# A change to a kernel

A Trainium2 kernel in Tile for eight cores. Each change is traced through the code before it is run; then its result is given, and at the end why.

## The inputs

From the reference program:

~~~python
kernel_name = 'mk_adaln_ffn_d2_seqx_r4_bd82c9'
~~~

The reference program's inputs, by name, type and shape, before any split over the cores:

~~~text
x: bfloat16 [64, 64, 1024]
cond_128: bfloat16 [64, 128]
fside_S_0: bfloat16 [64]
L0_cond_weight: bfloat16 [64, 16, 9]
L0_cond_c_weight: bfloat16 [64, 128]
L0_ffn_W_base: bfloat16 [1024, 1024]
L0_ffn_b_base: bfloat16 [1024]
L0_ffn_W_router: bfloat16 [8, 1024]
L0_ffn_lora_A: bfloat16 [8, 16, 1024]
L0_ffn_lora_B: bfloat16 [8, 1024, 16]
L1_cond_W0: bfloat16 [128, 128]
L1_cond_b0: bfloat16 [128]
L1_cond_W1: bfloat16 [128, 128]
L1_cond_b1: bfloat16 [128]
L1_cond_W2: bfloat16 [128, 8]
L1_cond_b2: bfloat16 [8]
L1_cond_weight: bfloat16 [8, 64, 64, 1]
L1_cond_bias_k: bfloat16 [8, 64]
L1_ffn_W_base: bfloat16 [1024, 1024]
L1_ffn_b_base: bfloat16 [1024]
L1_ffn_W_gate: bfloat16 [8, 1024]
L1_ffn_W_thr: bfloat16 [1024]
L1_ffn_b_thr: bfloat16 [1]
L1_ffn_A_w: bfloat16 [8, 16, 1024]
L1_ffn_B_w: bfloat16 [8, 1024, 16]
~~~

## The kernel

This version passes the check below. Lines that stand in the diff are not repeated here, as marked.

~~~python
from concourse import mybir
import concourse.bass as bass
from contextlib import ExitStack
from concourse.libnrt import PhysicalAddress, get_dma_mask_from_physical, logical_to_physical_core_id
BF = mybir.dt.bfloat16
F32 = mybir.dt.float32
ALU = mybir.AluOpType
ACTF = mybir.ActivationFunctionType
AX = mybir.AxisListType
ALL = ("core_a", "core_b", "hbm")
P = 128
NS = 8
C = 64
# ... lines 14 to 19 stand in the diff
BIG = 3.0e38
CHUNKS = [(q, h * 512, 512) for q in range(2) for h in range(2)] + [(2, 0, 512), (2, 512, 256), (2, 768, 256)]
CHUNKS += [(3, h * 256, 256) for h in range(4)]
def input_shard_spec():
# ... lines 24 to 32 stand in the diff
        "L1_ffn_W_thr": (ALL,),
        "L1_ffn_A_w": (None, None, ALL),
        "L1_ffn_B_w": (None, ALL, None),
    }
def kernel(tc, ins, outs):
    nc = tc.nc
    out = outs[0]
    groups = [list(range(8))]
    x = ins["x"]
# ... lines 42 to 62 stand in the diff
        pad(0)
        zero = cp.tile([P, 256], BF, name="zero")
        nc.vector.memset(zero[:], 0.0)
        junk = cp.tile([P, 1], F32, name="junk")
        nc.scalar.activation(junk[:], zero[:, 0:1], ACTF.Gelu)
        def warm(n):
# ... lines 69 to 93 stand in the diff
            nc.gpsimd.affine_select(
                out=kmask[:], in_=kmask[:], compare_op=ALU.is_ge, fill=0.0, base=0,
                pattern=[[-8, 8]], channel_multiplier=1,
            )
            nc.gpsimd.affine_select(
# ... lines 99 to 116 stand in the diff
        wc0 = cp.tile([P, P], BF, name="wc0")
        wc1 = cp.tile([P, P], BF, name="wc1")
        wc2 = cp.tile([P, 8], BF, name="wc2")
        bc0 = cp.tile([P, 1], BF, name="bc0")
        bc1 = cp.tile([P, 1], BF, name="bc1")
        b2b = cp.tile([P, 8], BF, name="b2b")
        wk = cp.tile([P, 4, C], BF, name="wk")
# ... lines 124 to 324 stand in the diff
            nc.scalar.copy(attT[:], tat[:])
        def aggb_2():
            pab = pm.tile([P, NS * C], F32, name="mm")
            nc.tensor.matmul(pab[:], lhsT=attT[:], rhs=bkd[:].rearrange("p n o -> p (n o)"), start=True, stop=True)
            nc.scalar.copy(aggb[:], pab[:])
        prod = cp.tile([P, 4, C, 8], F32, name="prod")
        aggw = cp.tile([P, 4, C], F32, name="aggw")
        aggd = cp.tile([P, 4, 2, C], BF, name="aggd")
        def agg_prod(eng, q):
            eng.tensor_tensor(
                prod[:, q], wkT[:].rearrange("p k o -> p o k"),
                attP[:, q].unsqueeze(1).to_broadcast([P, C, 8]), op=ALU.mult,
            )
        def agg_sum(q):
            nc.vector.reduce_sum(aggw[:, q], prod[:, q], axis=AX.X)
            nc.vector.tensor_copy(aggd[0:C, q, 0, :], aggw[0:C, q])
            nc.vector.tensor_copy(aggd[C:P, q, 1, :], aggw[C:P, q])
# ... lines 342 to 361 stand in the diff
                nc.vector.tensor_scalar(nmx[:], m8[:, 0:1], -1.0, None, op0=ALU.mult)
                nc.scalar.activation(ex[:], lt, ACTF.Exp, bias=nmx[:])
                nc.vector.memset(m8[:, 2:8], BIG)
                mr = sp.tile([P, 8], F32, name="mr")
                nc.vector.match_replace(mr[:], m8[:], lt, BIG)
                nc.vector.scalar_tensor_tensor(
                    w[:], mr[:], BIG, ex[:], op0=ALU.is_ge, op1=ALU.mult, accum_out=ws[:]
                )
            else:
                es = sp.tile([P, 1], F32, name="es")
                ez = sp.tile([P, 1], F32, name="ez")
                nc.scalar.activation(ez[:], hp[:, P + 8:P + 9], ACTF.Exp, bias=nbth[:], scale=-1.0)
                nc.vector.reduce_max(nmx[:], lt, axis=AX.X, negate=True)
                nc.scalar.activation(ex[:], lt, ACTF.Exp, bias=nmx[:], accum_out=es[:])
                nc.vector.tensor_scalar(ez[:], ez[:], 1.0, 8.0, op0=ALU.add, op1=ALU.mult)
                nc.vector.reciprocal(ez[:], ez[:])
                between()
                nc.vector.tensor_tensor(es[:], es[:], ez[:], op=ALU.mult)
                nc.vector.scalar_tensor_tensor(
                    w[:], ex[:], es[:], zf8[:], op0=ALU.subtract, op1=ALU.max, accum_out=ws[:]
                )
                nc.vector.scalar_tensor_tensor(ws[:], ws[:], 0.0, ws[:], op0=ALU.is_equal, op1=ALU.add)
            rs = sp.tile([P, 1], F32, name="rs")
# ... lines 385 to 391 stand in the diff
        class Ffn:
            def __init__(self, layer, yt, pieces, evict):
                self.layer, self.yt, self.pieces, self.evict = layer, yt, pieces, evict
                self.accs = {}
            def down(self):
                self.hp = lora_a(self.layer, self.yt)
            def gate(self, *between):
                self.hw = gates(self.layer, self.hp, *between)
            def base(self, i, lo=0, hi=KB):
# ... lines 401 to 410 stand in the diff
                self.hT = sp.tile([P, P], BF, name="hT")
                nc.scalar.mul(self.hT[:], ht[:], 2.0)
# ... lines 413 to 420 stand in the diff
        x1 = [cp.tile([P, L], BF, name=f"x1_{q}") for q in range(4)]
# ... lines 422 to 432 stand in the diff
        def mix(q, lo=0, hi=KB, n=4):
            for k0 in range(lo, hi, n):
                pcv = pm.tile([P, 4, P], F32, name="mm")
                for b in range(n):
                    nc.tensor.matmul(
                        pcv[:, b, :], lhsT=x1[q][:, (k0 + b) * P:(k0 + b + 1) * P],
                        rhs=aggd[:, q].rearrange("p d o -> p (d o)"), start=True, stop=True,
                    )
                nc.vector.tensor_tensor(
                    y0[q][:, k0:k0 + n, :], pcv[:, 0:n, :],
                    aggb[:, q * P:(q + 1) * P].unsqueeze(1).to_broadcast([P, n, P]), op=ALU.add,
                )
        def layer1(q):
            def evict(acc, c0, n):
                for i, (cq, d0, m) in enumerate(CHUNKS):
                    if cq == q and c0 <= d0 < c0 + n:
# ... lines 449 to 462 stand in the diff
                mix(mixed)
# ... lines 464 to 470 stand in the diff
            f.finish(0)
            if nxt:
                nxt.down()
# ... lines 474 to 550 stand in the diff
            return logical_to_physical_core_id(chip + rank, arm.node_id_4, trn_type="TRN2")
        for arm in tc.SwitchCoreId([mybir.EngineType.Pool, mybir.EngineType.SP], n=256):
            me = arm.logical % 8
            root = phys(0, arm)
            if me == 0:
                cc.wait_entry_barrier(synchronizes=[land[0][:]])
                total = sum(get_dma_mask_from_physical(phys(r, arm), root).bit_count() for r in range(1, 8))
                for i, (q, c0, n) in enumerate(CHUNKS):
                    cc.wait_inc(cc.sems[i], total, acquire=[land[i][:]])
                    nc.sync.dma_start(out=outv[q, :, :, c0:c0 + n], in_=land[i][:])
            else:
                to = PhysicalAddress.from_phys(root, node_id=arm.node_id_4)
                mask = get_dma_mask_from_physical(phys(me, arm), root)
                for i in range(nch):
                    cc.remote_dma(
                        land[i][:, me, :], land[i][:, 0, :], remote_sem=cc.sems[i],
                        pid=to.pnc, routing_id=to.rid, dma_engine_mask=mask,
                    )
~~~

## The check

Each version is built for the chip and then run in the instruction-level simulator with its race detector on. The run must end, and the outputs must be finite and agree with the reference within bounds. A version can fail by a data race, a semaphore race, a deadlock, NaN or inf, wrong values, a read of memory that it has not written, or a refusal by the build. The simulator fills memory that was never written with NaN and refuses most reads of bytes that still belong to an earlier tile. Tile gives a tile its slot at its first write; tiles of one tag take their slots in the order in which the code first writes them, while other ready work may be reordered; a deadlock over slots is found when the kernel is built. The race detector takes semaphore waits and drains, with what follows from them, as order. Queue order serves between TensorE's matmuls and transposes, except in the row-tile case below; on another engine it does not order a compute instruction's write after an earlier compute instruction's read, whatever the distance. It also counts as data races, when nothing orders them, two engines on one PSUM bank and 32-partition quadrant, reads included; two matmuls from different row tiles of one tiling mode into one bank and quadrant; and two Pool instructions in which different Q7 cores both read or both write the same 16 partitions, the cores being counted from each operand's start partition. A wait on an engine's compute instruction covers its earlier compute instructions. Most reads of SBUF or PSUM bytes last written under another tensor's name are refused, padding included.

## Change 1, to the kernel above

~~~diff
--- before.py
+++ after.py
@@ -14,6 +14,9 @@
 L = 1024
 KB = 8
 XW = 1032
+NA = 17
+ND0 = KB * NA + L + P
+CUT0 = [0, KB * NA + 2 * P, KB * NA + 5 * P, ND0]
 PA = 652
 PB = 640
 GO = 140
@@ -24,9 +27,9 @@
     return {
         "x": (ALL, None, None),
         "cond_128": (ALL, None),
-        "L0_ffn_W_base": (None, ALL),
-        "L0_ffn_W_router": (None, ALL),
-        "L0_ffn_lora_A": (None, None, ALL),
+        "L0_ffn_W_base": (ALL, None),
+        "L0_ffn_W_router": (ALL, None),
+        "L0_ffn_lora_A": (ALL, None, None),
         "L0_ffn_lora_B": (None, ALL, None),
         "L1_ffn_W_base": (None, ALL),
         "L1_ffn_W_gate": (None, ALL),
@@ -42,21 +45,22 @@
     with (
         tc.sbuf_pool(name="const", bufs=1) as cp,
         tc.sbuf_pool(name="small", bufs=4) as sp,
-        tc.psum_pool(name="pm", bufs=5) as pm,
-        tc.psum_pool(name="ph", bufs=2) as ph,
+        tc.psum_pool(name="pm", bufs=6) as pm,
+        tc.psum_pool(name="ph", bufs=1) as ph,
         tc.psum_pool(name="pt", bufs=1) as pt,
         ExitStack() as stack,
     ):
-        wta = [cp.tile([P, KB, PA], BF, name=f"wta{i}") for i in range(2)]
-        wtb = [cp.tile([P, KB, PB], BF, name=f"wtb{i}") for i in range(2)]
+        w0 = [cp.tile([P, 8, b - a], BF, name=f"w0_{a}") for a, b in zip(CUT0, CUT0[1:])]
+        wta = cp.tile([P, KB, PA], BF, name="wta")
+        wtb = cp.tile([P, KB, PB], BF, name="wtb")
         land = [cp.tile([P, 8, n], BF, name=f"land{i}") for i, (_, _, n) in enumerate(CHUNKS)]
         nch = len(CHUNKS)
         cc = stack.enter_context(tc.collective(
-            replica_groups=groups, shared_outs=[*(t[:] for t in wta + wtb + land)], sems=nch + 4,
+            replica_groups=groups, shared_outs=[*(t[:] for t in w0 + [wta, wtb] + land)], sems=nch + 5,
         ))
         order = stack.enter_context(tc.manual_schedule())
         xx = [cp.tile([P, 2, XW], BF, name=f"xx{q}") for q in range(4)]
-        xs = [(xx[n // 2], n % 2) for n in range(NS)]
+        xr = cp.tile([P, 4, L], BF, name="xr")
         def pad(q):
             nc.vector.memset(xx[q][:, :, 0:4], 0.0)
             nc.vector.memset(xx[q][:, :, 1026:XW], 0.0)
@@ -69,25 +73,16 @@
             pw = ph.tile([P, 512], F32, name="h")
             for _ in range(n):
                 nc.tensor.matmul(pw[:, 0:256], lhsT=zero[:, 0:P], rhs=zero[:], start=True, stop=True)
-        warm(13)
-        for q in range(1, 4):
-            pad(q)
-        gmask = cp.tile([C, 4], BF, name="gmask")
-        nc.gpsimd.memset(gmask[:], 1.0)
-        nc.gpsimd.affine_select(
-            out=gmask[:], in_=gmask[:], compare_op=ALU.is_ge, fill=0.0, base=0,
-            pattern=[[-16, 4]], channel_multiplier=1,
-        )
-        nc.gpsimd.affine_select(
-            out=gmask[:], in_=gmask[:], compare_op=ALU.is_ge, fill=0.0, base=15,
-            pattern=[[16, 4]], channel_multiplier=-1,
-        )
+        warm(10)
+        pad(1)
         ident = cp.tile([P, P], BF, name="ident")
         nc.gpsimd.memset(ident[:], 1.0)
         nc.gpsimd.affine_select(
             out=ident[:], in_=ident[:], compare_op=ALU.is_equal, fill=0.0, base=0,
             pattern=[[-1, P]], channel_multiplier=1,
         )
+        ones = cp.tile([1, P], BF, name="ones")
+        nc.vector.memset(ones[:], 1.0)
         kmask = cp.tile([P, 8], BF, name="kmask")
         def build_kmask():
             nc.gpsimd.memset(kmask[:], 1.0)
@@ -99,18 +94,19 @@
                 out=kmask[:], in_=kmask[:], compare_op=ALU.is_ge, fill=0.0, base=7,
                 pattern=[[8, 8]], channel_multiplier=-1,
             )
-        def load_x(eng, q, up, s=slice(0, 2)):
-            lo, o = (C, 3) if up else (0, 4)
+        def load_x(eng, q, z):
             eng.dma_start(
-                out=xx[q][lo:lo + C, s, o:o + L], in_=x[2 * q + s.start:2 * q + s.stop].rearrange("n c l -> c n l")
-            )
-        def shift_x(copy, q):
-            copy(xx[q][C:P, :, 3:3 + L], xx[q][0:C, :, 4:4 + L])
+                out=xx[q][z:P:2, :, 4 - z:4 - z + L], in_=x[2 * q:2 * q + 2].rearrange("n c l -> c n l")
+            )
+        def load_r(q):
+            nc.sync.dma_start(out=xr[:, q, :], in_=x[2 * q:2 * q + 2].rearrange("n c l -> (n c) l"))
         cwn = cp.tile([C, 16, 9], BF, name="cwn")
-        wn = [cp.tile([P, 8, P], BF, name=f"wn{i}") for i in range(2)]
-        an = [cp.tile([P, P], BF, name=f"an{i}") for i in range(2)]
+        wn0 = cp.tile([P, L], BF, name="wn0")
+        an0 = cp.tile([NA, L], BF, name="an0")
+        wn1 = cp.tile([P, 8, P], BF, name="wn1")
+        an1 = cp.tile([P, P], BF, name="an1")
+        rn1 = cp.tile([9, P], BF, name="rn1")
         bn = [cp.tile([P, 8, 16], BF, name=f"bn{i}") for i in range(2)]
-        rn = [cp.tile([8 + i, P], BF, name=f"rn{i}") for i in range(2)]
         condn = cp.tile([NS, P], BF, name="condn")
         ccwn = cp.tile([C, P], BF, name="ccwn")
         fsb = cp.tile([P, C], BF, name="fsb")
@@ -124,201 +120,213 @@
         bk = cp.tile([P, C], BF, name="bk")
         nc.vector.memset(bk[:], 0.0)
         bth = cp.tile([P, 1], BF, name="bth")
+        brow = cp.tile([1, 2, L], BF, name="brow")
         bb = [cp.tile([P, L], BF, name=f"bb{i}") for i in range(2)]
-        nc.sync.dma_start(out=cwn[:], in_=ins["L0_cond_weight"][:, :, :])
-        load_x(nc.scalar, 0, True, slice(0, 1))
-        load_x(nc.sync, 0, False, slice(0, 1))
-        load_x(nc.scalar, 0, True, slice(1, 2))
-        load_x(nc.sync, 0, False, slice(1, 2))
-        nc.scalar.dma_start(out=wn[0][:], in_=ins["L0_ffn_W_base"].rearrange("(p b) d -> p b d", b=8))
-        load_x(nc.sync, 1, False)
-        load_x(nc.scalar, 1, True)
-        nc.sync.dma_start(out=an[0][:], in_=ins["L0_ffn_lora_A"].rearrange("e r d -> (e r) d"))
-        nc.scalar.dma_start(out=rn[0][:], in_=ins["L0_ffn_W_router"][:, :])
-        load_x(nc.sync, 2, False)
-        load_x(nc.sync, 3, False)
+        nc.sync.dma_start(out=wn0[:], in_=ins["L0_ffn_W_base"][:, :])
+        nc.scalar.dma_start(out=an0[0:16, :], in_=ins["L0_ffn_lora_A"].rearrange("e r d -> (e r) d"))
+        nc.sync.dma_start(out=an0[16:17, :], in_=ins["L0_ffn_W_router"][:, :])
+        nc.scalar.dma_start(out=cwn[:], in_=ins["L0_cond_weight"][:, :, :])
+        load_x(nc.sync, 0, 0)
+        load_x(nc.scalar, 0, 1)
+        load_x(nc.sync, 1, 0)
+        load_x(nc.sync, 1, 1)
         nc.sync.dma_start(out=bn[0][:], in_=ins["L0_ffn_lora_B"].rearrange("e o r -> o e r"))
-        wrep = cp.tile([C, 10, 4, 16], BF, name="wrep")
-        nc.vector.memset(wrep[:, 9], 0.0)
-        def fill_wrep(eng, k0, k1):
-            n = k1 - k0
-            eng.tensor_tensor(
-                wrep[:, k0:k1], cwn[:, :, k0:k1].rearrange("c i k -> c k i").unsqueeze(2).to_broadcast([C, n, 4, 16]),
-                gmask[:].unsqueeze(1).unsqueeze(3).to_broadcast([C, n, 4, 16]), op=ALU.mult,
-            )
-        fill_wrep(nc.vector, 0, 6)
-        fill_wrep(nc.gpsimd, 6, 9)
         nc.gpsimd.dma_start(out=condn[:], in_=ins["cond_128"][:, :])
         nc.gpsimd.dma_start(out=ccwn[:], in_=ins["L0_cond_c_weight"][:, :])
         nc.gpsimd.dma_start(out=fsb[:], in_=ins["fside_S_0"][:].partition_broadcast(P))
         nc.gpsimd.dma_start(out=wc0[:], in_=ins["L1_cond_W0"][:, :])
         nc.gpsimd.dma_start(out=bc0[:], in_=ins["L1_cond_b0"][:].rearrange("(p a) -> p a", a=1))
-        nc.gpsimd.dma_start(out=wc1[:], in_=ins["L1_cond_W1"][:, :])
-        nc.gpsimd.dma_start(out=bc1[:], in_=ins["L1_cond_b1"][:].rearrange("(p a) -> p a", a=1))
-        nc.gpsimd.dma_start(out=wc2[:], in_=ins["L1_cond_W2"][:, :])
-        nc.sync.dma_start(out=b2b[:], in_=ins["L1_cond_b2"][:].partition_broadcast(P))
-        nc.sync.dma_start(
-            out=wk[:], in_=ins["L1_cond_weight"].rearrange("(a k) o i z -> (k o) a (i z)", k=2)
-        )
-        nc.sync.dma_start(out=bk[0:8, :], in_=ins["L1_cond_bias_k"][:, :])
-        nc.sync.dma_start(out=bth[:], in_=ins["L1_ffn_b_thr"][:].partition_broadcast(P))
-        pay = [cp.tile([P, PA + PB], BF, name=f"pay{i}") for i in range(2)]
-        for i in range(2):
-            nc.vector.memset(pay[i][:, P + 8 + i:GO], 0.0)
-        def shard_w(i):
+        def gather(j, dst, src):
+            sem = cc.sems[nch + j]
+            inc = cc.remote_dma_broadcast_einops(dst[:], src, remote_sem=sem, repeat="R p f -> S p R f")
+            cc.wait_inc(sem, inc, acquire=[dst[:]])
+        pay0 = cp.tile([P, ND0], BF, name="pay0")
+        pay1 = cp.tile([P, PA + PB], BF, name="pay1")
+        nc.vector.memset(pay1[:, P + 9:GO], 0.0)
+        def gather0(j):
+            gather(j, w0[j], pay0[:, CUT0[j]:CUT0[j + 1]])
+        def strided(t, kb):
+            o = kb // 4 * 512 + 3 - kb % 4
+            return t[:, o:o + 509:4]
+        def shard_w0(kbs, copy):
+            tw = pm.tile([P, 8, P], BF, name="mm")
+            n = len(kbs)
+            for j, kb in enumerate(kbs):
+                nc.tensor.transpose(tw[:, j, :], strided(wn0, kb), ident[:])
+            o = KB * NA + kbs[0] * P
+            copy(pay0[:, o:o + n * P], tw[:, 0:n, :].rearrange("p a b -> p (a b)"))
+        def shard_a0():
+            ta = pt.tile([P, KB, NA + 1], BF, name="t")
+            for kb in range(KB):
+                nc.tensor.transpose(ta[:, kb, 0:NA], strided(an0, kb), ident[0:NA, 0:NA])
+            nc.vector.tensor_copy(pay0[:, 0:KB * NA].rearrange("p (k a) -> p k a", a=NA), ta[:, :, 0:NA])
+        def shard_b(i, dst):
+            tb = pt.tile([P, P], BF, name="t")
+            nc.tensor.transpose(tb[:], bn[i][:].rearrange("o e r -> o (e r)"), ident[:])
+            nc.vector.tensor_copy(dst, tb[:])
+        def shard_w1():
             tw = pm.tile([P, 8, P], BF, name="mm")
             for b in range(8):
-                nc.tensor.transpose(tw[:, b, :], wn[i][:, b, :], ident[:])
-            return tw
-        def shard_w_out(i, tw):
+                nc.tensor.transpose(tw[:, b, :], wn1[:, b, :], ident[:])
             for h in range(2):
                 c = GO + 512 * h
-                dst = pay[i][:, c:c + 512].rearrange("d (p b) -> d b p", b=8)
+                dst = pay1[:, c:c + 512].rearrange("d (p b) -> d b p", b=8)
                 nc.scalar.copy(dst, tw[:, :, 64 * h:64 * h + 64])
-        def shard_a(i):
-            nr = 8 + i
+        def shard_a1():
             ta = pt.tile([P, P + 16], BF, name="t")
-            nc.tensor.transpose(ta[:, 0:P], an[i][:], ident[:])
-            nc.tensor.transpose(ta[:, P:P + nr], rn[i][:], ident[0:nr, 0:nr])
-            nc.vector.tensor_copy(pay[i][:, 0:P + nr], ta[:, 0:P + nr])
-        def shard_b(i):
-            tb = pt.tile([P, P], BF, name="t")
-            nc.tensor.transpose(tb[:], bn[i][:].rearrange("o e r -> o (e r)"), ident[:])
-            nc.vector.tensor_copy(pay[i][:, PA + 512:PA + PB], tb[:])
-        def gather(i, part):
-            dst = (wta, wtb)[part][i]
-            src = pay[i][:, 0:PA] if part == 0 else pay[i][:, PA:PA + PB]
-            sem = cc.sems[nch + 2 * i + part]
-            inc = cc.remote_dma_broadcast_einops(dst[:], src, remote_sem=sem, repeat="R p f -> S p R f")
-            cc.wait_inc(sem, inc, acquire=[dst[:]])
-        tcw = pt.tile([P, 5, C], BF, name="t")
-        for m in range(5):
-            nc.tensor.transpose(
-                tcw[:, m, :], wrep[:, 2 * m:2 * m + 2].rearrange("c k g i -> c (k g i)"), ident[0:C, 0:C]
-            )
-        cw = cp.tile([P, 5, C], BF, name="cw")
-        nc.vector.tensor_copy(cw[:], tcw[:])
-        y0 = [cp.tile([P, KB, P], BF, name=f"y0_{q}") for q in range(4)]
+            nc.tensor.transpose(ta[:, 0:P], an1[:], ident[:])
+            nc.tensor.transpose(ta[:, P:P + 9], rn1[:], ident[0:9, 0:9])
+            nc.vector.tensor_copy(pay1[:, 0:P + 9], ta[:, 0:P + 9])
+        cwd = cp.tile([C, 10, 16, 2], BF, name="cwd")
+        nc.vector.memset(cwd[:], 0.0)
+        cw = cp.tile([P, 14, 16], BF, name="cw")
+        nc.vector.memset(cw[:], 0.0)
+        shard_w0([0, 1], nc.vector.tensor_copy)
+        shard_a0()
+        shard_w0([2, 3, 4], nc.scalar.copy)
+        shard_w0([5, 6, 7], nc.scalar.copy)
+        gather0(0)
+        for z in range(2):
+            nc.vector.tensor_copy(cwd[:, 1 - z:10 - z, :, z], cwn[:].rearrange("c i k -> c k i"))
+        gather0(1)
+        warm(2)
+        tcw = ph.tile([P, 10, 16], F32, name="h")
+        for a in range(10):
+            for g in range(4):
+                nc.tensor.matmul(
+                    tcw[32 * g:32 * g + 32, a, :], lhsT=cwd[:, a].rearrange("c i z -> c (i z)"),
+                    rhs=ident[0:C, 16 * g:16 * g + 16], start=True, stop=True,
+                )
+        nc.vector.tensor_copy(cw[:, 2:12, :], tcw[:])
         sbc = cp.tile([P, NS * C], F32, name="sbc")
-        def conv(q, hb):
-            pcv = pm.tile([P, 4, P], F32, name="mm")
-            for s, b in ((s, b) for s in range(2) for b in range(4)):
-                kb = hb * 4 + b
-                t, j = xs[2 * q + s]
-                if True:
-                    for m in range(5):
-                        o = kb * P + 2 * m
-                        nc.tensor.matmul(
-                            pcv[:, b, s * C:(s + 1) * C], lhsT=t[:, j, o:o + P], rhs=cw[:, m, :],
-                            start=(m == 0), stop=(m == 4),
-                        )
-            return pcv
-        def conv_out(q, hb, pcv):
-            nc.vector.tensor_tensor(
-                y0[q][:, hb * 4:hb * 4 + 4, :], pcv[:],
-                sbc[:, q * P:(q + 1) * P].unsqueeze(1).to_broadcast([P, 4, P]), op=ALU.add,
-            )
-        warm(2)
-        c00 = conv(0, 0)
-        shard_w_out(0, shard_w(0))
-        c01 = conv(0, 1)
-        tct = ph.tile([P, 80], BF, name="h")
+        tct = pt.tile([P, 80], BF, name="t")
         nc.tensor.transpose(tct[:, 0:8], condn[:], ident[0:8, 0:8])
         nc.tensor.transpose(tct[:, 8:72], ccwn[:], ident[0:C, 0:C])
         ct = cp.tile([P, 72], BF, name="ct")
         nc.vector.tensor_copy(ct[:], tct[:, 0:72])
         condT, ccwT = ct[:, 0:8], ct[:, 8:72]
-        shift_x(nc.vector.tensor_copy, 2)
-        c10 = conv(1, 0)
-        shard_a(0)
-        gather(0, 0)
         ps = ph.tile([P, NS, C], F32, name="h")
         for n in range(NS):
             nc.tensor.matmul(ps[:, n, :], lhsT=ct[:, n:n + 1].to_broadcast([P, P]), rhs=ccwT, start=True, stop=True)
         nc.vector.tensor_tensor(
             sbc[:].rearrange("p (n c) -> p n c", c=C), ps[:], fsb[:].unsqueeze(1).to_broadcast([P, NS, C]), op=ALU.add
         )
-        conv_out(0, 0, c00)
-        conv_out(0, 1, c01)
-        conv_out(1, 0, c10)
-        nc.gpsimd.dma_start(out=bb[0][:], in_=ins["L0_ffn_b_base"][:].partition_broadcast(P))
-        nc.gpsimd.dma_start(out=wn[1][:], in_=ins["L1_ffn_W_base"].rearrange("(p b) d -> p b d", b=8))
-        nc.gpsimd.dma_start(out=an[1][:], in_=ins["L1_ffn_A_w"].rearrange("e r d -> (e r) d"))
-        nc.gpsimd.dma_start(out=rn[1][0:8, :], in_=ins["L1_ffn_W_gate"][:, :])
-        nc.gpsimd.dma_start(out=rn[1][8:9, :], in_=ins["L1_ffn_W_thr"][:].rearrange("(a c) -> a c", a=1))
+        y0 = [cp.tile([P, KB, P], BF, name=f"y0_{q}") for q in range(4)]
+        def conv(q):
+            pcv = [pm.tile([P, 2, 2, C], F32, name="mm") for _ in range(4)]
+            for s in range(2):
+                for h in range(2):
+                    for m in range(6):
+                        o = 512 * h + 2 * m
+                        for g in range(4):
+                            r = slice(32 * g, 32 * g + 32)
+                            nc.tensor.matmul(
+                                pcv[g][:, s, h, :], lhsT=xx[q][r, s, o:o + 509:4],
+                                rhs=cw[r, 2 * m:2 * m + 4, :].rearrange("p f c -> p (f c)"),
+                                start=(m == 0), stop=(m == 5),
+                            )
+            bias = sbc[:, q * P:(q + 1) * P].rearrange("p (s g c) -> p s g c", s=2, g=4)
+            dst = y0[q][:].rearrange("p k (s g c) -> p s k g c", s=2, g=4)
+            for g in range(4):
+                nc.vector.tensor_tensor(
+                    dst[:, :, :, g, :], pcv[g][:].rearrange("p s h (f c) -> p s (h f) c", c=16),
+                    bias[:, :, g, :].unsqueeze(2).to_broadcast([P, 2, KB, 16]), op=ALU.add,
+                )
+        conv(0)
+        conv(1)
+        shard_b(0, pay0[:, ND0 - P:ND0])
+        nc.gpsimd.dma_start(out=wc1[:], in_=ins["L1_cond_W1"][:, :])
+        nc.gpsimd.dma_start(out=bc1[:], in_=ins["L1_cond_b1"][:].rearrange("(p a) -> p a", a=1))
+        gather0(2)
+        pad(2)
+        pad(3)
+        load_r(0)
+        load_r(1)
+        load_x(nc.sync, 2, 0)
+        load_x(nc.sync, 2, 1)
+        nc.sync.dma_start(out=wn1[:], in_=ins["L1_ffn_W_base"].rearrange("(p b) d -> p b d", b=8))
+        nc.sync.dma_start(out=an1[:], in_=ins["L1_ffn_A_w"].rearrange("e r d -> (e r) d"))
+        nc.sync.dma_start(out=rn1[0:8, :], in_=ins["L1_ffn_W_gate"][:, :])
+        nc.sync.dma_start(out=rn1[8:9, :], in_=ins["L1_ffn_W_thr"][:].rearrange("(a c) -> a c", a=1))
+        nc.sync.dma_start(out=bn[1][:], in_=ins["L1_ffn_B_w"].rearrange("e o r -> o e r"))
+        load_r(2)
+        load_x(nc.sync, 3, 0)
+        load_x(nc.sync, 3, 1)
+        load_r(3)
+        for i in range(2):
+            nc.gpsimd.dma_start(out=brow[:, i, :], in_=ins[f"L{i}_ffn_b_base"][:].rearrange("(a l) -> a l", a=1))
+        nc.gpsimd.dma_start(out=wc2[:], in_=ins["L1_cond_W2"][:, :])
+        nc.gpsimd.dma_start(out=b2b[:], in_=ins["L1_cond_b2"][:].partition_broadcast(P))
+        nc.gpsimd.dma_start(
+            out=wk[:], in_=ins["L1_cond_weight"].rearrange("(a k) o i z -> (k o) a (i z)", k=2)
+        )
+        nc.gpsimd.dma_start(out=bk[0:8, :], in_=ins["L1_cond_bias_k"][:, :])
+        nc.gpsimd.dma_start(out=bth[:], in_=ins["L1_ffn_b_thr"][:].partition_broadcast(P))
         build_kmask()
-        c11 = conv(1, 1)
-        shard_b(0)
-        gather(0, 1)
-        nc.gpsimd.dma_start(out=bn[1][:], in_=ins["L1_ffn_B_w"].rearrange("e o r -> o e r"))
-        nc.gpsimd.dma_start(out=bb[1][:], in_=ins["L1_ffn_b_base"][:].partition_broadcast(P))
-        conv_out(1, 1, c11)
-        p1 = ph.tile([P, 8], F32, name="h")
-        nc.tensor.matmul(p1[:], lhsT=wc0[:], rhs=condT, start=True, stop=True)
+        def spread_bias(i):
+            for h in range(0, L, 512):
+                pb = pm.tile([P, 512], F32, name="mm")
+                nc.tensor.matmul(pb[:], lhsT=ones[:], rhs=brow[:, i, h:h + 512], start=True, stop=True)
+                nc.scalar.copy(bb[i][:, h:h + 512], pb[:])
+        def residual(eng, q):
+            eng.tensor_tensor(xr[:, q, :], xr[:, q, :], bb[0][:], op=ALU.add)
         h1 = cp.tile([P, 8], BF, name="h1")
-        nc.scalar.activation(h1[:], p1[:], ACTF.Gelu, bias=bc0[:])
-        shift_x(nc.scalar.copy, 3)
-        c20 = conv(2, 0)
-        conv_out(2, 0, c20)
-        p2 = ph.tile([P, 8], F32, name="h")
-        nc.tensor.matmul(p2[:], lhsT=wc1[:], rhs=h1[:], start=True, stop=True)
         h2 = cp.tile([P, 8], BF, name="h2")
-        nc.scalar.activation(h2[:], p2[:], ACTF.Gelu, bias=bc1[:])
-        c21 = conv(2, 1)
-        conv_out(2, 1, c21)
         wkd = cp.tile([P, 4, 2, C], BF, name="wkd")
         wkT = cp.tile([P, 8, C], BF, name="wkT")
-        nc.vector.tensor_copy(wkd[:], wk[:].unsqueeze(2).to_broadcast([P, 4, 2, C]))
-        p3 = ph.tile([P, 8, 8], F32, name="h")
-        for n in range(NS):
-            nc.tensor.matmul(p3[:, n, :], lhsT=h2[:, n:n + 1].to_broadcast([P, P]), rhs=wc2[:], start=True, stop=True)
         lg = cp.tile([P, 8, 8], F32, name="lg")
-        nc.vector.tensor_tensor(lg[:], p3[:], b2b[:].unsqueeze(1).to_broadcast([P, 8, 8]), op=ALU.add)
         lmx = cp.tile([P, 8], F32, name="lmx")
-        nc.vector.reduce_max(lmx[:], lg[:], axis=AX.X)
-        nc.vector.tensor_tensor(lg[:], lg[:], lmx[:].unsqueeze(2).to_broadcast([P, 8, 8]), op=ALU.subtract)
-        nc.scalar.activation(lg[:], lg[:], ACTF.Exp)
-        c30 = conv(3, 0)
-        conv_out(3, 0, c30)
         lsm = cp.tile([P, 8], F32, name="lsm")
-        nc.vector.reduce_sum(lsm[:], lg[:], axis=AX.X)
-        nc.vector.reciprocal(lsm[:], lsm[:])
         att = cp.tile([P, 8, 8], F32, name="att")
-        nc.vector.tensor_tensor(att[:], lg[:], lsm[:].unsqueeze(2).to_broadcast([P, 8, 8]), op=ALU.mult)
         attb = cp.tile([P, P], BF, name="attb")
-        nc.vector.memset(attb[:, C:P], 0.0)
-        nc.vector.tensor_copy(attb[:, 0:C], att[:].rearrange("p n k -> p (n k)"))
         attP = cp.tile([P, 4, 8], F32, name="attP")
-        av = att[:].rearrange("p (q s) k -> p q s k", s=2)
-        nc.vector.tensor_copy(attP[0:C], av[0:C, :, 0, :])
-        nc.vector.tensor_copy(attP[C:P], av[C:P, :, 1, :])
         nbth = cp.tile([P, 1], F32, name="nbth")
-        nc.vector.tensor_scalar(nbth[:], bth[:], -1.0, None, op0=ALU.mult)
-        twk = pt.tile([P, 4, 2, C], BF, name="t")
-        for a in range(4):
-            nc.tensor.transpose(
-                twk[:, a].rearrange("p k o -> p (k o)"), wkd[:, a].rearrange("p d i -> p (d i)"), ident[:]
-            )
-        nc.scalar.copy(wkT[:], twk[:].rearrange("p a k o -> p (a k) o"))
         krep = cp.tile([P, 16, 8], BF, name="krep")
-        nc.gpsimd.tensor_copy(krep[:], ident[:, 0:8].unsqueeze(1).to_broadcast([P, 16, 8]))
-        pbk = ph.tile([P, C], F32, name="h")
-        nc.tensor.matmul(
-            pbk[:], lhsT=krep[:].rearrange("p n k -> p (n k)"), rhs=bk[:], start=True, stop=True
-        )
         bkn = cp.tile([P, C], BF, name="bkn")
-        nc.scalar.copy(bkn[:], pbk[:])
-        c31 = conv(3, 1)
-        conv_out(3, 1, c31)
-        xb = cp.tile([P, 4, L], BF, name="xb")
-        def residual(eng, q):
-            for s, o in ((0, 4), (1, 3)):
-                t, j = xs[2 * q + s]
-                r = slice(s * C, (s + 1) * C)
-                eng.tensor_tensor(xb[r, q, :], t[r, j, o:o + L], bb[0][r, :], op=ALU.add)
+        bkd = cp.tile([P, NS, C], BF, name="bkd")
+        def hidden(w, b, src, dst):
+            pz = ph.tile([P, 8], F32, name="h")
+            nc.tensor.matmul(pz[:], lhsT=w[:], rhs=src, start=True, stop=True)
+            nc.scalar.activation(dst[:], pz[:], ACTF.Gelu, bias=b[:])
+        def att_logits():
+            p3 = ph.tile([P, 8, 8], F32, name="h")
+            for n in range(NS):
+                nc.tensor.matmul(
+                    p3[:, n, :], lhsT=h2[:, n:n + 1].to_broadcast([P, P]), rhs=wc2[:], start=True, stop=True
+                )
+            nc.vector.tensor_tensor(lg[:], p3[:], b2b[:].unsqueeze(1).to_broadcast([P, 8, 8]), op=ALU.add)
+            nc.vector.reduce_max(lmx[:], lg[:], axis=AX.X)
+            nc.vector.tensor_tensor(lg[:], lg[:], lmx[:].unsqueeze(2).to_broadcast([P, 8, 8]), op=ALU.subtract)
+            nc.scalar.activation(lg[:], lg[:], ACTF.Exp)
+            nc.vector.tensor_copy(wkd[:], wk[:].unsqueeze(2).to_broadcast([P, 4, 2, C]))
+            nc.vector.reduce_sum(lsm[:], lg[:], axis=AX.X)
+            nc.vector.reciprocal(lsm[:], lsm[:])
+            nc.vector.tensor_tensor(att[:], lg[:], lsm[:].unsqueeze(2).to_broadcast([P, 8, 8]), op=ALU.mult)
+            nc.vector.memset(attb[:, C:P], 0.0)
+            nc.vector.tensor_copy(attb[:, 0:C], att[:].rearrange("p n k -> p (n k)"))
+            av = att[:].rearrange("p (q s) k -> p q s k", s=2)
+            nc.vector.tensor_copy(attP[0:C], av[0:C, :, 0, :])
+            nc.vector.tensor_copy(attP[C:P], av[C:P, :, 1, :])
+            nc.vector.tensor_scalar(nbth[:], bth[:], -1.0, None, op0=ALU.mult)
+            nc.gpsimd.tensor_copy(krep[:], ident[:, 0:8].unsqueeze(1).to_broadcast([P, 16, 8]))
+        def att_weights():
+            twk = pt.tile([P, 4, 2, C], BF, name="t")
+            for a in range(4):
+                nc.tensor.transpose(
+                    twk[:, a].rearrange("p k o -> p (k o)"), wkd[:, a].rearrange("p d i -> p (d i)"), ident[:]
+                )
+            nc.scalar.copy(wkT[:], twk[:].rearrange("p a k o -> p (a k) o"))
+            pbk = ph.tile([P, C], F32, name="h")
+            nc.tensor.matmul(
+                pbk[:], lhsT=krep[:].rearrange("p n k -> p (n k)"), rhs=bk[:], start=True, stop=True
+            )
+            nc.scalar.copy(bkn[:], pbk[:])
+            nc.gpsimd.tensor_tensor(
+                bkd[:], bkn[:].unsqueeze(1).to_broadcast([P, NS, C]),
+                kmask[:].unsqueeze(2).to_broadcast([P, NS, C]), op=ALU.mult,
+            )
         aggb = cp.tile([P, NS * C], F32, name="aggb")
         attT = cp.tile([P, P], BF, name="attT")
-        bkd = cp.tile([P, NS, C], BF, name="bkd")
         def aggb_1():
             tat = pt.tile([P, P], BF, name="t")
             nc.tensor.transpose(tat[:], attb[:], ident[:])
@@ -342,20 +350,24 @@
         zf8 = cp.tile([P, 8], F32, name="zf8")
         nc.vector.memset(zf8[:], 0.0)
         def lora_a(layer, yt):
-            nr = 8 + layer
             hp = ph.tile([P, P + 16], F32, name="h")
             for kb in range(KB):
-                nc.tensor.matmul(
-                    hp[:, 0:P + nr], lhsT=yt[:, kb, :], rhs=wta[layer][:, kb, 0:P + nr],
-                    start=(kb == 0), stop=(kb == KB - 1),
-                )
+                if layer == 0:
+                    o, w = hp[:, 0:P + 8].rearrange("p (e a) -> p e a", a=NA), w0[0][:, :, kb * NA:(kb + 1) * NA]
+                else:
+                    o, w = hp[:, 0:P + 9], wta[:, kb, 0:P + 9]
+                nc.tensor.matmul(o, lhsT=yt[:, kb, :], rhs=w, start=(kb == 0), stop=(kb == KB - 1))
             return hp
         def gates(layer, hp, between=lambda: None):
             ex = sp.tile([P, 8], F32, name="ex")
             w = sp.tile([P, 8], F32, name="w")
             ws = sp.tile([P, 1], F32, name="ws")
             nmx = sp.tile([P, 1], F32, name="nmx")
-            lt = hp[:, P:P + 8]
+            if layer == 0:
+                hv = hp[:, 0:P + 8].rearrange("p (e a) -> p e a", a=NA)
+                lt, hv = hv[:, :, 16], hv[:, :, 0:16]
+            else:
+                lt, hv = hp[:, P:P + 8], hp[:, 0:P].rearrange("p (e r) -> p e r", r=16)
             if layer == 0:
                 m8 = sp.tile([P, 8], F32, name="m8")
                 nc.vector.max(m8[:], lt)
@@ -385,7 +397,7 @@
             nc.vector.reciprocal(rs[:], ws[:])
             hw = sp.tile([P, 8, 16], BF, name="hw")
             nc.vector.scalar_tensor_tensor(
-                hw[:], hp[:, 0:P].rearrange("p (e r) -> p e r", r=16), rs[:],
+                hw[:], hv, rs[:],
                 w[:].unsqueeze(2).to_broadcast([P, 8, 16]), op0=ALU.mult, op1=ALU.mult,
             )
             return hw
@@ -401,10 +413,17 @@
                 c0, n = self.pieces[i]
                 if lo == 0:
                     self.accs[i] = pm.tile([P, 512], F32, name="mm")
-                wa, wb = wta[self.layer], wtb[self.layer]
+                acc = self.accs[i][:, 0:n]
+                if self.layer == 0:
+                    acc = acc.rearrange("p (r o) -> p r o", o=P)
                 for kb in range(lo, hi):
-                    w = wa[:, kb, GO + c0:GO + c0 + n] if c0 < 512 else wb[:, kb, c0 - 512:c0 - 512 + n]
-                    nc.tensor.matmul(self.accs[i][:, 0:n], lhsT=self.yt[:, kb, :], rhs=w, start=(kb == 0), stop=False)
+                    if self.layer == 0:
+                        j = 0 if kb < 2 else 1 if kb < 5 else 2
+                        o = KB * NA + kb * P - CUT0[j]
+                        w = w0[j][:, c0 // P:(c0 + n) // P, o:o + P]
+                    else:
+                        w = wta[:, kb, GO + c0:GO + c0 + n] if c0 < 512 else wtb[:, kb, c0 - 512:c0 - 512 + n]
+                    nc.tensor.matmul(acc, lhsT=self.yt[:, kb, :], rhs=w, start=(kb == 0), stop=False)
             def turn(self):
                 ht = pt.tile([P, P], BF, name="t")
                 nc.tensor.transpose(ht[:], self.hw[:].rearrange("p e r -> p (e r)"), ident[:])
@@ -413,8 +432,10 @@
             def finish(self, i, evicts=None):
                 c0, n = self.pieces[i]
                 acc = self.accs[i][:, 0:n]
-                b = wtb[self.layer][:, c0 // P:(c0 + n) // P, 512:PB]
-                nc.tensor.matmul(acc, lhsT=self.hT[:], rhs=b, start=False, stop=True)
+                b = w0[2][:, c0 // P:(c0 + n) // P, 3 * P:4 * P] if self.layer == 0 else wtb[:, c0 // P:(c0 + n) // P, 512:PB]
+                nc.tensor.matmul(
+                    acc.rearrange("p (r o) -> p r o", o=P), lhsT=self.hT[:], rhs=b, start=False, stop=True
+                )
                 for d, m in evicts or [(0, n)]:
                     self.evict(acc[:, d:d + m], c0 + d, m)
                 return acc, c0
@@ -422,11 +443,7 @@
         x1b = [cp.tile([P, L], BF, name=f"x1b_{q}") for q in range(4)]
         def layer0(q):
             def evict(acc, c0, n):
-                step = 256 if q == 3 and c0 else n
-                for d in range(0, n, step):
-                    nc.vector.tensor_tensor(
-                        x1[q][:, c0 + d:c0 + d + step], acc[:, d:d + step], xb[:, q, c0 + d:c0 + d + step], op=ALU.add
-                    )
+                nc.vector.tensor_tensor(x1[q][:, c0:c0 + n], acc, xr[:, q, c0:c0 + n], op=ALU.add)
             return Ffn(0, y0[q], [(0, 512), (512, 512)], evict)
         def add_b1(eng, q, lo=0, hi=L):
             eng.tensor_tensor(x1b[q][:, lo:hi], x1[q][:, lo:hi], bb[1][:, lo:hi], op=ALU.add)
@@ -449,14 +466,11 @@
                         nc.vector.tensor_tensor(
                             land[i][:, 0, :], acc[:, d0 - c0:d0 - c0 + m], x1b[q][:, d0:d0 + m], op=ALU.add
                         )
-            return Ffn(1, y0[q], [(0, 512), (512, 512)] if q < 3 else [(0, 512), (512, 256), (768, 256)], evict)
+            pieces = [(0, 512), (512, 512)], [(0, 512), (512, 256), (768, 256)], [(c, 256) for c in range(0, L, 256)]
+            return Ffn(1, y0[q], pieces[max(0, q - 1)], evict)
         f0 = [layer0(q) for q in range(4)]
         f1 = [layer1(q) for q in range(4)]
         nc.vector.memset(aggd[:], 0.0)
-        nc.gpsimd.tensor_tensor(
-            bkd[:], bkn[:].unsqueeze(1).to_broadcast([P, NS, C]),
-            kmask[:].unsqueeze(2).to_broadcast([P, NS, C]), op=ALU.mult,
-        )
         def first(f, mixed=None, extra=()):
             f.base(0, 0, 6)
             if mixed is not None:
@@ -464,7 +478,7 @@
             for e in extra:
                 e()
             f.base(0, 6, 8)
-        def second(f, nxt=None, halfmix=None):
+        def second(f, nxt=None):
             f.base(1, 0, 2)
             f.turn()
             f.base(1, 2, 4)
@@ -474,77 +488,91 @@
                 nxt.gate()
             f.base(1, 4, 8)
             f.finish(1)
-        nc.vector.memset(aggd[:], 0.0)
-        agg_prod(nc.gpsimd, 0)
-        nc.gpsimd.tensor_tensor(
-            bkd[:], bkn[:].unsqueeze(1).to_broadcast([P, NS, C]),
-            kmask[:].unsqueeze(2).to_broadcast([P, NS, C]), op=ALU.mult,
-        )
-        f0[0].down()
-        f0[0].gate()
+        hidden(wc0, bc0, condT, h1)
+        warm(8)
+        fa, fb = f0[0], f0[1]
+        fa.down()
+        fa.base(0, 0, 2)
+        fa.base(1, 0, 2)
+        fa.gate()
+        fb.down()
+        fb.base(0, 0, 2)
+        fb.base(1, 0, 2)
+        fb.gate()
+        fa.base(0, 2, 5)
+        fa.turn()
+        fa.base(1, 2, 5)
+        hidden(wc1, bc1, h1[:], h2)
+        fb.base(0, 2, 5)
+        fb.turn()
+        fb.base(1, 2, 5)
+        spread_bias(0)
+        residual(nc.vector, 0)
+        fa.base(0, 5, 8)
+        fa.finish(0)
+        fa.base(1, 5, 8)
+        fa.finish(1)
+        residual(nc.vector, 1)
+        fb.base(0, 5, 8)
+        fb.finish(0)
+        fb.base(1, 5, 8)
+        fb.finish(1)
+        att_logits()
+        conv(2)
+        shard_w1()
+        shard_a1()
+        gather(3, wta, pay1[:, 0:PA])
+        f0[2].down()
+        f0[2].gate()
+        f0[2].base(0, 0, 4)
+        shard_b(1, pay1[:, PA + 512:PA + PB])
+        gather(4, wtb, pay1[:, PA:PA + PB])
+        att_weights()
+        residual(nc.gpsimd, 2)
+        for q in range(4):
+            agg_prod(nc.gpsimd, q)
+        f0[2].base(0, 4, 8)
+        spread_bias(1)
+        add_b1(nc.gpsimd, 0)
+        add_b1(nc.gpsimd, 1)
+        aggb_1()
+        f0[2].turn()
+        conv(3)
         agg_sum(0)
-        aggb_1()
-        f0[0].base(0)
-        tw1 = shard_w(1)
-        f0[0].turn()
-        shard_w_out(1, tw1)
-        f0[1].down()
-        residual(nc.vector, 0)
-        f0[0].finish(0)
-        shard_a(1)
-        gather(1, 0)
-        f0[1].gate()
-        f0[0].base(1, 0, 4)
-        shard_b(1)
-        gather(1, 1)
-        f0[0].base(1, 4, 8)
+        f0[2].base(1, 0, 4)
         aggb_2()
-        f0[0].finish(1)
-        for q in (1, 2, 3):
-            agg_prod(nc.gpsimd, q)
-        residual(nc.gpsimd, 2)
-        add_b1(nc.gpsimd, 0)
-        first(f0[1], 0, [lambda: residual(nc.vector, 1)])
-        second(f0[1], f1[0])
-        add_b1(nc.gpsimd, 1)
-        first(f1[0], None, [lambda: agg_sum(1), lambda: agg_sum(2)])
-        second(f1[0], f0[2])
-        first(f0[2], 1)
-        second(f0[2], f1[1])
+        f0[2].finish(0)
+        f0[2].base(1, 4, 8)
+        mix(0)
+        f0[2].finish(1)
+        f1[0].down()
+        f1[0].gate()
+        first(f1[0], None, [lambda: agg_sum(1), lambda: residual(nc.vector, 3)])
+        second(f1[0], f0[3])
+        first(f0[3], 1, [lambda: agg_sum(2)])
+        second(f0[3], f1[1])
         first(f1[1], 2, [lambda: add_b1(nc.vector, 2)])
+        agg_sum(3)
         second(f1[1], f1[2])
-        first(f1[2], None, [lambda: agg_sum(3), lambda: residual(nc.vector, 3)])
-        f0[3].down()
+        first(f1[2], 3, [lambda: add_b1(nc.vector, 3)])
         f1[2].turn()
-        f0[3].gate()
-        f0[3].base(0, 0, 2)
+        f1[2].base(1, 0, 4)
         f1[2].finish(0)
-        f0[3].base(0, 2, 8)
-        f0[3].turn()
-        f0[3].base(1, 0, 2)
-        f0[3].finish(0)
-        f0[3].base(1, 2, 6)
-        add_b1(nc.vector, 3, 0, 512)
-        mix(3, 0, 4)
-        f0[3].base(1, 6, 8)
-        f0[3].finish(1)
-        f1[2].base(1, 0, 3)
-        mix(3, 4, 6, 2)
-        f1[2].base(1, 3, 4)
-        mix(3, 6, 8, 2)
+        f1[3].down()
+        f1[3].gate()
         f1[2].base(1, 4, 8)
-        acc, c0 = f1[2].finish(1, [(0, 256)])
-        f1[3].down()
-        f1[3].gate(lambda: f1[2].evict(acc[:, 256:512], c0 + 256, 256))
-        add_b1(nc.vector, 3, 512, 1024)
+        f1[2].finish(1)
+        f1[2].base(2)
+        f1[2].finish(2)
         f1[3].base(0)
         f1[3].turn()
         f1[3].base(1, 0, 4)
         f1[3].finish(0)
         f1[3].base(1, 4, 8)
         f1[3].finish(1)
-        f1[3].base(2)
-        f1[3].finish(2)
+        for i in (2, 3):
+            f1[3].base(i)
+            f1[3].finish(i)
         outv = out.rearrange("(R q s) c l -> q (s c) R l", q=4, s=2)
         def phys(rank, arm):
             chip = arm.logical - arm.logical % 8
~~~

### Trace

1. Hunks in order.
   - Constants: NA=17, ND0=1288, CUT0=[0,392,776,1288].
   - Shards: L0 W_base, W_router and lora_A split on dim 0.
   - Pools: pm 5→6, ph 2→1, pt 1. Layer 0 weights become `w0` (three tiles); sems nch+5; `xr` added.
   - Setup: gmask dropped, `ones` added, `load_x` interleaves on a partition step of 2.
   - Shards and conv: `pay0`/`pay1`, five gathers, `cwd`/`cw`, conv in four row tiles with one PSUM tile each.
   - Attention code moves into functions; `spread_bias` fills `bb`; `residual` updates `xr` in place.
   - lora_a, gates, base and finish get layer 0 views; the pieces change; the main order is rewritten.

2. PSUM space. pm 6 + ph 1 + pt 1 = 8 banks. The largest tiles, `[P,512]` F32 and `[P,8,P]` BF, are each 2 KiB, one bank. The pools fill PSUM exactly.

3. SBUF growth. `w0` is 8·1288·2 = 20608 bytes, against 20672 for the old pair of layer 0 tiles. `xr` replaces `xb` at 8 KiB. `brow` adds 4 KiB; wrep and gmask leave. Growth is small.

4. pay0 coverage. `shard_a0` writes 0:136. `shard_w0([0,1])` starts at 136 and ends at 392, `[2,3,4]` fills 392:776, `[5,6,7]` fills 776:1160, and B goes to ND0−P=1160:1288. `gather0(0)` comes after the first two, `gather0(1)` needs the third, and `gather0(2)` follows `shard_b(0,…)`. Every sent byte has a writer.

5. Does an odd transpose width corrupt `ta`? The Trainium skill's PSUM page says that a 2-byte transpose of odd count zeroes the half-word after the last element. `ta` is `[P, KB, NA + 1]`, a row of 36 bytes, so each transpose starts on a word and the zero falls in column 17. The copy reads `ta[:, :, 0:NA]`. No value is hit.

6. Semaphores. nch=11; the gathers use `cc.sems[nch+j]` for j=0..4, indices 11..15 of 16, once each. The landing transfers use 0..10. No increment is shared.

7. Conv weights. `tcw[32g+2i+z, a, n]` = cwd[16g+n, a, i, z]. cwd holds tap k at a=k+1 for z=0 and a=k for z=1; the rest is memset. cw slot = a+2, with slots 0, 1, 12 and 13 zero. The four writes go to partitions 32g from column tiles of one row range, so to distinct quadrants; each 16-column product starts and stops alone.

8. Conv arithmetic. The stationary operand reads index 512h+2m+4p; partition z holds x at index−4+z. With slot 2m+f: z=0 gives k=2m+f−3 and x at base+2m−4 = base+k−f−1; z=1 gives k=2m+f−2 and x at base+2m−3 = base+k−f−1. A 9-tap window needs base+u+k−4, so u=3−f in both. For f=0 the taps run −3,−1,…,7 and −2,0,…,8; for f=3, 0,…,10 and 1,…,11. All nine are present, extras meet zeros, and the last slot is 2·5+3=13. `strided` uses `kb // 4 * 512 + 3 - kb % 4`, the same order. Weights and activations agree.

9. Conv edges. The top index is 512+10+508=1030, below 1032. Pads cover 0:4 and 1026:1032; loads cover 4:1028 and 3:1027. All four `pad` calls precede their loads in the code. Nothing unwritten is read.

10. Do four row tiles collide in a bank? Row tile g writes only `pcv[g]`, a tile of its own bank. Groups (s,h) run one after another, with `start=(m == 0)` and `stop=(m == 5)`; a later start clears bits only, and the earlier sums are complete. A reused slot was read by VectorE or ScalarE before release, and that read waits for the old matmuls. This closes the race.

11. Conv evacuation. dst is [P,2,8,16] with steps 64,128,1; the source is steps 128,16,1; the bias is 64,0,1. Three free dims each, one PSUM input. Legal, and the bias index q·128+64s+16g+c matches `sbc`.

12. Layer 0 operands. kb=0 reads w0[0] at 136:264, kb=1 at 264:392; kb=2 starts w0[1] at 0; kb=7 reads w0[2] 256:384, and B is 384:512. `acc` viewed (r o) with r = rank gives natural positions, matching `xr`. lora_a writes 8×17=136 columns; `lt` takes column 16 and `hv` 0:16, one expert per rank. The right side of the tuple is evaluated before `hv` is rebound.

13. Can ph with one slot deadlock? The order is fa.down, fa.gate, fb.down, fb.gate, `hidden`, att_logits, f0[2].down/gate, then att_weights. In `second`, `nxt.down()` and `nxt.gate()` follow each other with no ph tile between. Each hp has its last read before the next ph write. pt tiles are also read directly after being written. No cycle.

14. pm slots. fa and fb hold four and spread_bias takes two, read by ScalarE: six. They are finished before conv(2). Later f0[2] holds one, spread_bias(1) passes, and conv(3) needs four: five live. Would rotating slots block on the held accumulator? The allocation takes from a free pool, so conv(3) takes slots that are released. Then two accumulators plus aggb_2 and mix fit.

15. Order of data in the main part.
   - `spread_bias(0)` precedes both residuals; residual(2) precedes f0[2].finish, and residual(3) precedes f0[3].
   - mix(0) follows agg_sum(0) and aggb_2; mix(1) runs in f0[3] after fb, mix(2) after agg_sum(2), mix(3) after agg_sum(3) and f0[3].
   - Each f1[q].down follows its mix. add_b1(2) and (3) come after x1 is written.
   - attP and wkT exist before agg_prod, kmask and bkn before bkd.

16. Pieces. q=0,1 use index 0, q=2 three pieces, q=3 four of 256. Each matches CHUNKS, so every land tile has an evict. Layer 1 c0=256 reads GO+256 to 652=PA, in range. The evict's middle lines are left out.

17. The K=1 bias matmul reads `ones`, memset, and `brow`, loaded; it writes a bank of its own, and ScalarE copies it out. pay1 gap 137:140 is memset; W fills 140:1164, B 1164:1292.

18. Weighing. No fault followed from any step. The riskiest new access is the four row-tile matmuls of `conv`; `pcv = [pm.tile([P, 2, 2, C], F32, name="mm") for _ in range(4)]` gives each a bank, which closes it. What remains uncertain is build acceptance of the small tile shapes and the slot policy around conv(3). A pass is the forecast.

Verdict before the run: it passes the check (chance of passing: 79 in 100).

### Result

The version passed the check.

## Why change 1 passed

A near version read memory that it had not written, or went out of bounds:

~~~text
concourse.bass_interp.WorkerFailure: Worker process crashed during simulation: 1 (exit code 1), 2 (exit code 1), 3 (exit code 1), 4 (exit code 1), 5 (exit code 1), 6 (exit code 1), 7 (exit code 1), 8 (exit code 1)
Worker 1 raised RuntimeError: Attempt to read data for sbuf tensor bb1_183 (id: 54) accessed memory that's uninitialized
(The other workers' errors are in this exception's `raised`, and on stderr.)
~~~

From that version to this one:

~~~diff
--- before.py
+++ after.py
@@ -532,8 +532,8 @@
         for q in range(4):
             agg_prod(nc.gpsimd, q)
+        f0[2].base(0, 4, 8)
+        spread_bias(1)
         add_b1(nc.gpsimd, 0)
         add_b1(nc.gpsimd, 1)
-        f0[2].base(0, 4, 8)
-        spread_bias(1)
         aggb_1()
         f0[2].turn()
~~~

The change moves the writer of `bb[1]`. Before it, `nc.gpsimd.dma_start(out=bb[1][:], in_=ins["L1_ffn_b_base"][:].partition_broadcast(P))` stood far ahead of `add_b1(nc.gpsimd, 0)`. Now `brow` is loaded and only `spread_bias(1)` fills `bb[1]`, through a one-row matmul with `ones` and `nc.scalar.copy(bb[i][:, h:h + 512], pb[:])` for h = 0 and 512.

The readers are `add_b1` calls, whose operand is `bb[1][:, lo:hi]`. In the passing version `spread_bias(1)` is traced before `add_b1(nc.gpsimd, 0)` and `add_b1(nc.gpsimd, 1)`, so both ScalarE copies become producers that the Pool reads wait for.

The near version traces both `add_b1` calls first. Dependencies follow the order in which the code writes instructions, so those reads have no producer; the later copy can only be held behind them. Its message names `bb1_183` as uninitialized. The first call to read it is likely `add_b1(nc.gpsimd, 0)`, which the message does not name.

The deciding rule comes from the message and the stated check: most reads of unwritten memory are refused, and this read of `bb[1]` was. `spread_bias(0)` likewise precedes `residual(nc.vector, 0)`. The four-row-tile `conv` is kept safe by one `pcv[g]` tile per row tile.

On a chip. No chip run of this version is shown, and a pass in the simulator leaves that open.

The trace in hindsight. The forecast was right. One sentence is false: step 16 says that the evict's middle lines are left out, but the printed loop and `if` are followed directly by lines 449 to 462, which stand in the diff and hold the write to `land[i][:, 0, :]`; its conclusion about the pieces holds. Steps 7 to 10 rightly close the conv arithmetic and its banks. Step 15 checks `spread_bias(0)` before the residuals and says "add_b1(2) and (3) come after x1 is written", but it does not test `spread_bias(1)` against `add_b1(nc.gpsimd, 0)`, the order the near version breaks; step 17 stops at ScalarE copying the bias out. Step 14 rested partly on the slot policy. The pass settles the doubts of step 18 about build acceptance and slots around `conv(3)`, for the build and simulator only.

To carry over. When a broadcast load is replaced by a compute routine that fills the same tile, check for each index that the call filling it stands in the code before the first call reading it.
